# A change to a kernel

A Trainium2 kernel in raw Bass. Each change is traced through the code before it is run; then its result is given, and at the end why.

## The inputs

From the reference program:

~~~python
kernel_name = 'mk_gnn_resnorm_d2_gnn_r8_07e23e'
~~~

The reference program's inputs, by name, type and shape:

~~~text
x: float32 [6250, 128]
src: int32 [100000]
dst: int32 [100000]
edge_attr_16: float32 [100000, 16]
L0_gnn_Wl: float32 [3, 128, 128]
L0_gnn_bl: float32 [3, 128]
L0_gnn_Wr: float32 [3, 128, 128]
L1_gnn_Wf: float32 [128, 272]
L1_gnn_bf: float32 [128]
L1_gnn_Ws: float32 [128, 272]
L1_gnn_bs: float32 [128]
L1_gnn_bn_gamma: float32 [128]
L1_gnn_bn_beta: float32 [128]
L1_gnn_ln_gamma: float32 [128]
L1_gnn_ln_beta: float32 [128]
~~~

## The kernel

This version passes the check below. Parts that the changes do not touch are left out, as marked.

~~~python
import concourse.bass as bass
from concourse import mybir
from concourse.alu_op_type import AluOpType as ALU
from contextlib import ExitStack
P = 128
N = 6250
E = 100000
F = 128
ED = 16
NW = -(-N // P)
NP = NW * P
NT = -(-E // P)
EP = NT * P
G = 4
UB = 16
GB = UB // G
NS = -(-(NT + NW - 1) // UB) * UB
NG = NS // G
NC = -(-NS // P)
CW = 7
NCH = NW // CW
FA = F + 1
PAD = 1 << 20
EPS = 1e-5
assert NW == CW * NCH and EP == P * NT
def build_gnn(nc, x, xT, src, dst, ea, eaT, w0, bl, blT, w1, we, b1, bn, out):
    f32, i32, bf16 = mybir.dt.float32, mybir.dt.int32, mybir.dt.bfloat16
    ACT = mybir.ActivationFunctionType
    X = mybir.AxisListType.X
    ctx = ExitStack()
    with ctx:
        def sb(name, shape, dt=f32):
            return ctx.enter_context(nc.sbuf_tensor(name, shape, dt))
        def sem(name):
            return ctx.enter_context(nc.semaphore(name))
        def dram(name, shape, dt=f32):
            return nc.dram_tensor(name, shape, dt).ap()
        def every_partition(row, n):
            return bass.AP(row.tensor, row.offset, [[0, P], [1, n]])
        y_dram = dram("y_dram", (NP, F))
        q_dram = dram("q_dram", (NP, 2 * F))
        dst_sorted = dram("dst_sorted", (NT, P), i32)
        src_sorted = dram("src_sorted", (NT, P), i32)
        eaT_sorted = dram("eaT_sorted", (ED, EP))
        regs_dram = dram("regs_dram", (3, NC * P), i32)
        fb_dst = dram("fb_dst", (EP, 1), i32)
        fb_src = dram("fb_src", (EP, 1), i32)
        fb_ea = dram("fb_ea", (EP, ED))
        x_sb = sb("x_sb", [P, NW * F])
        acc = sb("acc", [P, NW * FA])
        pq = sb("pq", [P, NW * 2 * F])
        r_off = NW * F
        res = pq[:, r_off:2 * r_off]
        dlo = sb("dlo", [P, NC * P])
        srcs = sb("srcs", [P, NC * P], i32)
        regs = sb("regs", [1, 3 * NC * P], i32)
        xT_sb = acc[:, 0:NW * F]
        zero = sb("zero", [P, 1])
        iota = sb("iota", [P, P])
        ident = sb("ident", [P, P])
        ones = sb("ones", [P, P])
        mask = sb("mask", [P, P])
        w0_sb = sb("w0_sb", [P, 3, 2 * F])
        w1_sb = sb("w1_sb", [P, 4 * F])
        we_sb = sb("we_sb", [ED, 2 * F])
        blT_sb = sb("blT_sb", [P, 3])
        bl2 = sb("bl2", [P, F])
        b1_sb = sb("b1_sb", [P, 2 * F])
        bn_sb = sb("bn_sb", [P, 4, F])
        inv = sb("inv", [P, NW])
        cnt = sb("cnt", [P, NW])
        gath = sb("gath", [P, UB, 2 * F])
        msg = gath[:, :, 0:FA]
        qg = gath[:, :, :].rearrange("p (g t) f -> p g t f", t=G)
        idx = sb("idx", [P, UB], i32)
# ... lines 76 to 78 left out
        Y_STAGE, Q_STAGE = 1792, 1792
        oh4 = work[:, 3584:4096].rearrange("p (u f) -> p u f", f=P)
        tmp = work[:, 3584:4480].rearrange("p (u f) -> p u f", f=F)
        tmp2 = work[:, 4480:5376].rearrange("p (u f) -> p u f", f=F)
        x1c = work[:, 5376:6272].rearrange("p (u f) -> p u f", f=F)
        oh = work[:, 0:2048].rearrange("p (g t f) -> p g t f", g=GB, t=G)
        ohT = work[:, 2048:3072].rearrange("p (g t f) -> p g t f", g=2, t=G)
        pre = work[:, 3072:5120].rearrange("p (g t f) -> p g t f", g=2, t=G)
        lg = work[:, 5120:7168].rearrange("p (g t f) -> p g t f", g=2, t=G)
        sg = work[:, 7168:7680].rearrange("p (t f) -> p t f", t=G)
        sp_ = work[:, 7680:8192].rearrange("p (t f) -> p t f", t=G)
        mm = work[:, 8192:9216].rearrange("p (g t f) -> p g t f", g=2, t=G)
        ea_sb = sb("ea_sb", [ED, UB, P])
        mean = sb("mean", [P, F])
        bscale = sb("bscale", [P, F])
        small = sb("small", [P, 4, F])
        st6 = sb("st6", [P, CW, 6])
        mv = sb("mv", [P, CW, 2])
        ve = sb("ve", [P, CW])
        rs = sb("rs", [P, CW])
        rt = sb("rt", [P, CW])
        nm = sb("nm", [P, CW])
# ... lines 101 to 107 left out
        def part(n, dt=f32):
            v = pq[:, at[0]:at[0] + n]
            at[0] += n
            return v if dt == f32 else v.bitcast(dt)
        d_nat = part(NT + 1, i32)
        d_f = part(NT + 1)
        junk = part(NT)
        d_win = work[:, 5376:5376 + NT // 2].bitcast(bf16)
        d_rows = part(NC * P, i32)
        s_rows = part(NC * P, i32)
        d_rowsf = part(NC * P)
        s_rowsf = part(NC * P)
        assert at[0] <= r_off
        NB = NW + 1
        sch = sb("sch", [P, 20, 52])
        schi = sb("schi", [P, 4, 52], i32)
        kcol = sb("kcol", [P, NC])
        tki = sb("tki", [P, NC], i32)
        tabf = sb("tabf", [P, 3, NC])
        tabi = sb("tabi", [P, 3, NC], i32)
        flag = sb("flag", [P, 1], i32)
        tri = sb("tri", [P, P])
        fd = sb("fd", [P, 1], i32)
# ... lines 131 to 138 left out
        ps = ctx.enter_context(nc.psum_tensor("ps", [P, 8, 512], f32))
        ps_prod = ps[:, 0:4, :].rearrange("p b (h f) -> p (b h) f", h=2)
        ps_tr = ps[:, 4:8, :].rearrange("p b (h f) -> p (b h) f", h=4)
        ps_pre = ps[:, 0:4, :].rearrange("p (g b) (h f) -> p g (b h) f", g=2, h=2)
        ps_ohT = ps[:, 4:6, :].rearrange("p g (t f) -> p g t f", t=G)
        ps_agg = ps[:, 6:8, :].rearrange("p g (t f) -> p g t f", t=G)
        names = """const loads dnat w0_in xT_first xT_rest y_written products dve cnt S
            tki tab tab_back idx_given idx_sorted ea_sorted rows rowsf rows_tr dlo_ready srcs_ready
            fl f_onehot f_rank f_pos f_scattered f_done
            idx_ready onehots tiles_added tiles_summed h_ready h_transposed h_copied
            prod_act prod_dve var_z rs_z coef_z x1_ready x1_tr x1_copied x1_prod p_done q_staged q_written x_kept acc_clear
            qi oh1 oh_tr oh_copied pre_ready added absd expd logd diffd sigd spd msgd agg
            agg_added bn_sum bn_sq sq_ready sq_used cen_ready bv_var bv_rs
            passed y_free q_free o_free f_free h_scaled var_a rs_a coef_a normed_a a_used var_b rs_b coef_b o_ready o_written ones_col"""
        s = {n: sem("s_" + n) for n in names.split()}
        s_msg = [sem(f"s_msg{u}") for u in range(UB)]
        s_qg = [sem(f"s_qg{g}") for g in range(GB)]
        s_ea = [sem(f"s_ea{g}") for g in range(GB)]
        LOADS = 8
        FROM_ONE = ("products", "prod_act", "prod_dve", "h_copied", "x1_copied", "x1_prod", "h_transposed", "x1_tr", "x_kept", "o_ready", "spd", "msgd", "diffd", "y_free", "o_free", "f_free")
        block = ctx.enter_context(nc.Block())
        def alone(engine):
            engine.sem_inc(s["passed"], 1)
        PAIRS = [(0, 1), (2, 3), (4, 5), (6,)]
        QUADS = [(0, 1, 2, 3), (4, 5, 6)]
        XT_PARTS = [(0, 2), (2, NCH)]
        P_BANKS = (0, 1, 6, 7)
        def y_staged(slot, w=0, n=CW):
            return work[:, bass.ds(slot * (CW * F) + (Y_STAGE + w * F), n * F)].rearrange("p (u f) -> p u f", f=F)
        def q_staged(slot, w=0, n=CW):
            return work[:, bass.ds(slot * (CW * 2 * F) + (Q_STAGE + w * 2 * F), n * 2 * F)]\
                .rearrange("p (u f) -> p u f", f=2 * F)
        def chunk(t, it, n):
            return t[:, bass.ds(it * (CW * n), CW * n)].rearrange("p (u f) -> p u f", f=n)
        @block.sync
        def _(sp):
# ... lines 175 to 182 left out
            for part_, (c0, c1) in zip(("xT_first", "xT_rest"), XT_PARTS):
                sp.dma_start(xT_sb[:, c0 * CW * P:c1 * CW * P], xT[:, c0 * CW * P:c1 * CW * P]).then_inc(s[part_], 16)
            d2 = dst[0:EP].rearrange("(t e) -> t e", e=P)
            s2 = src[0:EP].rearrange("(t e) -> t e", e=P)
            sp.dma_start(dst_sorted, d2).then_inc(s["idx_given"], 16)
            sp.dma_start(src_sorted, s2).then_inc(s["idx_given"], 16)
            with sp.Fori(0, NCH) as it:
                sp.wait_ge(s["prod_act"], (it + 1) * 2 + 1)
                sp.dma_start(y_dram[bass.ds(it * (CW * P), CW * P), :].rearrange("(u p) f -> p u f", p=P),
                             y_staged(it % 2)).then_inc(s["y_written"], 16)
                sp.wait_ge(s["y_written"], (it + 1) * 16)
                sp.sem_inc(s["y_free"], 1)
            sp.wait_ge(s["tki"], 1)
            unsorted = sp.value_load(flag[0:1, 0:1], min_val=0, max_val=P)
            with sp.If(unsorted > 0):
                with sp.Fori(0, NT) as t:
                    sp.wait_ge(s["f_free"], t + 1)
                    with nc.allow_non_contiguous_dma(reason="a column of indices"):
                        sp.dma_start(fd[:, :], dst[bass.ds(t * P, P)].rearrange("(e o) -> e o", o=1)).then_inc(s["fl"], 16)
# ... lines 202 to 207 left out
                with nc.allow_non_contiguous_dma(reason="edge attributes transposed"):
                    for h in range(2):
                        sp.dma_start(eaT_sorted[:, h * EP // 2:(h + 1) * EP // 2],
                                     fb_ea[h * EP // 2:(h + 1) * EP // 2, :].rearrange("e k -> k e"))\
                            .then_inc(s["ea_sorted"], 16)
            sp.wait_ge(s["tab"], 1)
            with nc.allow_non_contiguous_dma(reason="the schedule, transposed"):
# ... lines 215 to 218 left out
            with sp.If(unsorted < 1):
                sp.wait_ge(s["rows"], 2 * NC * 16)
                for h in range(2):
                    sp.dma_start(eaT_sorted[:, h * EP // 2:(h + 1) * EP // 2],
                                 eaT[:, h * EP // 2:(h + 1) * EP // 2]).then_inc(s["ea_sorted"], 16)
            with sp.Fori(0, 2) as layer:
                with sp.Fori(0, NCH) as it:
                    sp.wait_ge(s["prod_act"], ((layer + 1) * NCH + it + 1) * 2 + 1)
                    sp.wait_ge(s["prod_dve"], ((layer + 1) * NCH + it + 1) * 2 + 1)
                    sp.dma_start(y_dram[bass.ds(it * (CW * P), CW * P), :].rearrange("(u p) f -> p u f", p=P),
                                 y_staged(it % 2)).then_inc(s["y_written"], 16)
                    sp.wait_ge(s["y_written"], ((layer + 1) * NCH + it + 1) * 16)
                    sp.sem_inc(s["y_free"], 1)
            with sp.Fori(0, NCH) as it:
                sp.wait_ge(s["q_staged"], (it + 1) * 4 + 2)
                sp.dma_start(q_dram[bass.ds(it * (CW * P), CW * P), :].rearrange("(u p) f -> p u f", p=P),
                             q_staged(it % 2)).then_inc(s["q_written"], 16)
                sp.wait_ge(s["q_written"], (it + 1) * 16)
                sp.sem_inc(s["q_free"], 1)
            sp.wait_ge(s["ea_sorted"], 32)
            tile_regs = [sp.alloc_register(f"sp_tile{u}") for u in range(UB)]
            with sp.Fori(0, NG // GB) as m:
                sp.reg_load(tile_regs, regs[0:1, bass.ds(m * UB + 2 * NC * P, UB)])
                cols = [sp.snap(r, min_val=0, max_val=EP - P) for r in tile_regs]
                for g in range(GB):
                    sp.wait_ge(s["pre_ready"], m * GB + g + 1)
                    alone(sp)
                    for t in range(G):
                        sp.dma_start(ea_sb[:, g * G + t, :], eaT_sorted[:, bass.ds(cols[g * G + t], P)])\
                            .then_inc(s_ea[g], 16)
            full = N // P // CW * CW
            with sp.Fori(0, NCH - 1) as it:
                sp.wait_ge(s["o_ready"], it + 1 + 1)
                sp.dma_start(out[bass.ds(it * (CW * P), CW * P), :].rearrange("(u p) f -> p u f", p=P), hr)\
                    .then_inc(s["o_written"], 16)
                sp.wait_ge(s["o_written"], (it + 1) * 16)
                sp.sem_inc(s["o_free"], 1)
            sp.wait_ge(s["o_ready"], NCH + 1)
            last = (NCH - 1) * CW * P
            nfull = (N - last) // P
# ... lines 259 to 264 left out
        def _(pool):
# ... lines 266 to 271 left out
            gp.iota(iota[:, :], pattern=[[1, P]], base=0, channel_multiplier=0,
                    allow_small_or_imprecise_dtypes=True).then_inc(s["const"], 1)
            gp.iota(kcol[:, :], pattern=[[P, NC]], base=0, channel_multiplier=1,
                    allow_small_or_imprecise_dtypes=True).then_inc(s["const"], 1)
            pool.wait_ge(s["const"], 6)
            gp.affine_select(out=ident[:, :], in_=ident[:, :], compare_op=ALU.not_equal, fill=1.0, base=0,
# ... lines 278 to 293 left out
                    pool.sem_inc(s["f_free"], 1)
# ... lines 295 to 300 left out
            def sage_gathers(layer):
                pool.wait_ge(s["y_written"], (layer + 1) * (NCH * 16))
                alone(pool)
                with pool.Fori(0, NS // UB) as it:
                    for half in range(2):
                        pool.wait_ge(s["idx_ready"], layer * (2 * NS // UB) + it * 2 + half + 1)
                        alone(pool)
                        for u in range(half * UB // 2, (half + 1) * UB // 2):
                            pool.indirect_dma_start(
                                msg[:, u, 0:F], None, y_dram,
                                bass.IndirectOffsetOnAxis(ap=idx[:, u:u + 1], axis=0)).then_inc(s_msg[u], 16)
# ... lines 312 to 316 left out
                gp.tensor_copy(chunk(x_sb, it, F), x1c).then_inc(s["x_kept"], 1)
# ... lines 318 to 344 left out
        def _(pe):
# ... lines 346 to 377 left out
            def sage_sums(layer):
                with pe.Fori(0, NS // UB) as it:
                    for u in range(UB):
                        step = layer * NS + it * UB + u
                        pe.wait_ge(s_msg[u], layer * (NS // UB * 16) + (it + 1) * 16)
                        pe.wait_ge(s["onehots"], step + 1)
                        pe.wait_ge(s["tiles_added"], step + 1)
                        te.matmul(ps[:, u % 4, 0:FA], lhsT=oh4[:, u % 4, :], rhs=msg[:, u, :],
                                  start=True, stop=True).then_inc(s["tiles_summed"], 1)
            def sage_layer(layer):
                sage_sums(layer)
                pe.wait_ge(s["tiles_added"], (layer + 1) * NS + 4)
                alone(pe)
                with pe.Fori(0, NCH) as it:
                    c = layer * NCH + it
                    for k, wins in enumerate(QUADS):
                        pe.wait_ge(s["h_ready"], c * CW + wins[-1] + 1)
                        pe.wait_ge(s["h_copied"], c * 2 + 1)
                        for u in wins:
                            last = te.transpose(ps_tr[:, u, :], hr[:, u, :], ident[:, :])
                        last.then_inc(s["h_transposed"], 1)
                    for b, wins in enumerate(PAIRS):
                        pe.wait_ge(s["h_copied"], c * 2 + b // 2 + 1 + 1)
                        pe.wait_ge(s["prod_dve"] if b % 2 else s["prod_act"], (c + NCH) * 2 + 1)
                        for u in wins:
                            last = te.matmul(ps_prod[:, u, :], lhsT=hT[:, u, :],
                                             rhs=w0_sb[:, bass.ds(layer + 1, 1), :].rearrange("p a n -> p (a n)"),
                                             start=True, stop=True)
                        last.then_inc(s["products"], 1)
            with pe.Fori(0, 2) as layer:
                sage_layer(layer)
            sage_sums(2)
            pe.wait_ge(s["tiles_added"], 3 * NS + 4)
            with pe.Fori(0, NCH) as it:
                pe.wait_ge(s["x1_ready"], it + 1)
                pe.wait_ge(s["x1_copied"], it * 2 + 1)
                for wins in QUADS:
                    for u in wins:
                        last = te.transpose(ps_tr[:, u, :], x1c[:, u, :], ident[:, :])
                    last.then_inc(s["x1_tr"], 1)
                for b, wins in enumerate(PAIRS):
                    pe.wait_ge(s["x1_copied"], it * 2 + b // 2 + 1 + 1)
                    pe.wait_ge(s["p_done"], it * 4 + b + 1)
                    pe.wait_ge(s["q_staged"], it * 4 + b + 1)
                    for h in range(2):
                        for u in wins:
                            last = te.matmul(ps[:, 2 + b % 2 if h else P_BANKS[b], u % 2 * 2 * F:(u % 2 + 1) * 2 * F],
                                             lhsT=hT[:, u, :],
                                             rhs=w1_sb[:, h * 2 * F:(h + 1) * 2 * F], start=True, stop=True)
                    last.then_inc(s["x1_prod"], 1)
            pe.wait_ge(s["p_done"], NCH * 4 + 4)
            pe.wait_ge(s["q_staged"], NCH * 4 + 2)
            w_regs = [pe.alloc_register(f"pe_w{u}") for u in range(UB)]
            def load_windows(first):
                pe.reg_load(w_regs, regs[0:1, bass.ds(first + NC * P, UB)])
                return [pe.snap(r, min_val=0, max_val=(NW - 1) * 2 * F) for r in w_regs]
            def ok(g):
                return not isinstance(g, int) or 0 <= g < NG
            def conv_step(j, slot, m, wins, shift):
                g = j - 1
                if ok(g):
                    pe.wait_ge(s["oh_copied"], g + 3)
                    pe.wait_ge(s_ea[(slot - 1) % GB], ((g // GB if isinstance(g, int) else m - (1 if slot == 0 else 0)) + 1) * 64)
                    pe.wait_ge(s["added"], g + 3)
                    for t in range(G):
                        o = ps_pre[:, (slot - 1) % 2, t, :]
                        te.matmul(o, lhsT=ohT[:, (slot - 1) % 2, t, :],
                                  rhs=pq[:, bass.ds(wins[(slot - shift) * G + t], 2 * F)],
                                  start=True, stop=False)
                        last = te.matmul(o, lhsT=ea_sb[:, (slot - 1) % GB * G + t, :], rhs=we_sb[:, :],
                                         start=False, stop=True)
                    last.then_inc(s["pre_ready"], 1)
                if ok(j):
                    pe.wait_ge(s["oh1"], j + 1)
                    pe.wait_ge(s["oh_copied"], j + 1)
                    for t in range(G):
                        last = te.transpose(ps_ohT[:, slot % 2, t, :], oh[:, slot, t, :], ident[:, :])
                    last.then_inc(s["oh_tr"], 1)
                g = j - 3
                if ok(g):
                    pe.wait_ge(s["msgd"], g + 1 + 1)
                    pe.wait_ge(s["agg_added"], g * G + G)
                    for t in range(G):
# ... lines 461 to 471 left out
            for j in range(NG, NG + GB):
                conv_step(j, j % GB, NG // GB, wins, 0)
            pe.wait_ge(s["agg_added"], NS + 8)
            a3 = acc[:, :].rearrange("p (w f) -> p w f", f=FA)
            for w in range(0, NW, 4):
# ... lines 477 to 487 left out
        def _(act):
# ... lines 489 to 493 left out
            act.dma_start(w1_sb[:, :], w1).then_inc(s["loads"], 16)
            act.dma_start(we_sb[:, :], we).then_inc(s["loads"], 16)
            half = NW // 2 * P
            xv = x.rearrange("(w p) f -> p w f", p=P)
# ... lines 498 to 500 left out
            def first_products(it):
                act.wait_ge(s["products"], (it + 1) * 4 + 1)
                sc.copy(y_staged(it % 2), ps_prod[:, 0:CW, 0:F]).then_inc(s["prod_act"], 2)
                sc.copy(chunk(res, it, F), ps_prod[:, 0:CW, F:2 * F]).then_inc(s["prod_dve"], 2)
            first_products(0)
            with act.Fori(1, NCH) as it:
                act.wait_ge(s["y_free"], it)
                first_products(it)
            act.wait_ge(s["rows_tr"], 1)
            act.wait_ge(s["loads"], LOADS * 16)
            sc.copy(dlo[:, :], ps_tr[:, 0:NC, :].rearrange("p c e -> p (c e)")).then_inc(s["dlo_ready"], 1)
            act.wait_ge(s["srcs_ready"], 1)
            def sage_indices(layer):
                with act.Fori(0, NS // UB) as it:
                    for half in range(2):
                        at_ = it * UB + half * (UB // 2)
                        act.wait_ge(s["tiles_summed"], layer * NS + at_ + UB // 2)
                        sc.copy(idx[:, half * UB // 2:(half + 1) * UB // 2], srcs[:, bass.ds(at_, UB // 2)])\
                            .then_inc(s["idx_ready"], 1)
            with act.Fori(0, 2) as layer:
                sage_indices(layer)
                with act.Fori(0, NCH) as it:
                    c = layer * NCH + it
                    act.wait_ge(s["products"], (c + NCH) * 4 + 1)
                    for k, wins in enumerate(QUADS):
                        act.wait_ge(s["h_transposed"], c * 2 + k + 1 + 1)
                        alone(act)
                        sc.activation(hT[:, wins[0]:wins[-1] + 1, :], ps_tr[:, wins[0]:wins[-1] + 1, :], ACT.Relu,
                                      bias=blT_sb[:, bass.ds(layer, 1)]).then_inc(s["h_copied"], 1)
                    act.wait_ge(s["y_free"], c + NCH)
                    for b in (0, 2):
                        act.wait_ge(s["products"], (c + NCH) * 4 + b + 1 + 1)
                        w, n = PAIRS[b][0], len(PAIRS[b])
                        sc.copy(y_staged(it % 2, w, n), ps_prod[:, w:w + n, 0:F])
                        sc.copy(res[:, bass.ds(it * (CW * F) + w * F, n * F)].rearrange("p (u f) -> p u f", f=F),
                                ps_prod[:, w:w + n, F:2 * F]).then_inc(s["prod_act"], 1)
            sage_indices(2)
            act.preload_act_table_set("natural_log_exp_and_others")
            def inverse_deviation(k, n, ve_, rs_, used):
                act.wait_ge(s["var_" + k], n + 1)
                if not isinstance(n, int) or n > 0:
                    act.wait_ge(s[used[0]], n + used[1])
                sc.activation(rs_[:, :], ve_[:, :], ACT.Ln).then_inc(s["rs_" + k], 1)
                act.wait_ge(s["rs_" + k], n * 2 + 1)
                sc.activation(rs_[:, :], rs_[:, :], ACT.Exp, scale=-0.5).then_inc(s["rs_" + k], 1)
            def apply_norm(out_, in_, rs_, nm_):
                for u in range(CW):
                    last = sc.activation(out_[:, u, :], in_[:, u, :], ACT.Identity, bias=nm_[:, u:u + 1],
                                         scale=rs_[:, u:u + 1])
                return last
            def norm_x1(it):
                inverse_deviation("z", it, ve, rs, ("x1_ready", 0))
                act.wait_ge(s["coef_z"], it + 1)
                act.wait_ge(s["x_kept"], it + 1)
                act.wait_ge(s["x1_tr"], it * 2 + 1)
                apply_norm(x1c, hr, rs, nm).then_inc(s["x1_ready"], 1)
            def copy_q(it, last):
                act.wait_ge(s["x1_prod"], it * 4 + 1)
                for k, wins in enumerate(QUADS):
                    act.wait_ge(s["x1_tr"], it * 2 + k + 1 + 1)
                    sc.copy(hT[:, wins[0]:wins[-1] + 1, :], ps_tr[:, wins[0]:wins[-1] + 1, :]).then_inc(s["x1_copied"], 1)
                act.wait_ge(s["q_free"], it + 1)
                for b, wins in enumerate(PAIRS):
                    n = len(wins)
                    if b == 2 and not last:
                        norm_x1(it + 1)
                    act.wait_ge(s["x1_prod"], it * 4 + b + 1 + 1)
                    sc.copy(q_staged(it % 2, wins[0], n),
                            ps[:, 2 + b % 2, 0:n * 2 * F].rearrange("p (u f) -> p u f", f=2 * F)).then_inc(s["q_staged"], 1)
# ... lines 570 to 573 left out
            def ok(g):
                return not isinstance(g, int) or 0 <= g < NG
            def indices(g, slot):
                act.wait_ge(s["added"], g + 1)
                sc.copy(idx[:, slot * G:(slot + 1) * G], srcs[:, bass.ds(g * G, G)]).then_inc(s["qi"], 1)
            def conv_step(j, slot):
                g = j - 2
                if ok(g):
                    act.wait_ge(s["added"], g + 5)
                    if not isinstance(g, int) or g >= 1:
                        act.wait_ge(s["spd"], g)
                    log_ = lg[:, slot % 2, :, :]
                    sc.activation(log_, pre[:, slot % 2, :, :], ACT.Abs).then_inc(s["absd"], 1)
                if ok(j - 3):
                    act.wait_ge(s["diffd"], j - 3 + 2)
                    sc.activation(sg, sg, ACT.Exp).then_inc(s["sigd"], 1)
                if ok(g):
                    act.wait_ge(s["absd"], g + 1)
                    sc.activation(log_, log_, ACT.Exp, scale=-1.0).then_inc(s["expd"], 1)
                    act.wait_ge(s["expd"], g + 1)
                    sc.activation(log_, log_, ACT.Ln, bias=1.0).then_inc(s["logd"], 1)
                if ok(j + 2) and ok(j):
                    indices(j + 2, (slot + 2) % GB)
# ... lines 597 to 644 left out
        def _(dve):
# ... lines 646 to 648 left out
            def link(ins):
                chain[0] += 1
                ins.then_inc(s["dve"], 1)
                dve.wait_ge(s["dve"], base_chain[0] + chain[0])
            def in_loop(i, per_turn, before):
                base_chain[0] = before + i * per_turn
                chain[0] = 0
            S0, S_, AF, BF, NE, NN, ONE, C50, D50, DD, IND, KR, TK, WK, W128, JK = range(16)
            def row(r, a=0, b=NB):
                return sch[:, r, a:b]
# ... lines 659 to 707 left out
            with dve.If(unsorted > 0):
                with dve.Fori(0, NT) as t:
# ... lines 710 to 726 left out
                    v.tensor_copy(fpos[:, :], fcol[:, 2:3]).then_inc(s["f_pos"], 1)
            dve.wait_ge(s["products"], NCH * 4 + 1)
            v.memset(acc[:, :], 0.0).then_inc(s["acc_clear"], 1)
            dve.wait_ge(s["rows"], 2 * NC * 16)
# ... lines 731 to 736 left out
            dve.wait_ge(s["dlo_ready"], 1)
            dve.wait_ge(s["tab_back"], 64)
            dve.wait_ge(s["acc_clear"], 1)
            dve.wait_ge(s["loads"], LOADS * 16)
            w_regs = [dve.alloc_register(f"dve_w{u}") for u in range(UB)]
            a3 = acc[:, :].rearrange("p (w f) -> p w f", f=FA)
            def load_windows(first):
                dve.reg_load(w_regs, regs[0:1, bass.ds(first, UB)])
                return [dve.snap(r, min_val=0, max_val=(NW - 1) * FA) for r in w_regs]
            def sage_adds(layer):
                with dve.Fori(0, NS // UB) as it:
                    wins = load_windows(it * UB)
                    first = layer * NS + it * UB
                    def onehot(u):
                        dve.wait_ge(s["tiles_summed"], first + u + 13)
                        v.tensor_scalar(oh4[:, u % 4, :], iota[:, :], dlo[:, bass.ds(it * UB + u, 1)], None,
                                        ALU.is_equal).then_inc(s["onehots"], 1)
                    onehot(0)
                    onehot(1)
                    for u in range(UB):
                        if u + 2 < UB:
                            onehot(u + 2)
                        dve.wait_ge(s["tiles_summed"], first + u + 17)
                        dve.wait_ge(s["tiles_added"], first + u + 4)
                        a = acc[:, bass.ds(wins[u], FA)]
                        v.tensor_tensor(a, a, ps[:, u % 4, 0:FA], ALU.add).then_inc(s["tiles_added"], 1)
            def inverse_counts(layer):
                dve.wait_ge(s["tiles_added"], (layer + 1) * NS + 4)
                link(v.tensor_scalar(cnt[:, :], a3[:, :, F], 1.0, None, ALU.max))
                link(v.reciprocal(inv[:, :], cnt[:, :]))
                alone(dve)
            n_links = chain[0]
            with dve.Fori(0, 2) as layer:
                in_loop(layer, 2, n_links)
                sage_adds(layer)
                inverse_counts(layer)
                dve.wait_ge(s["prod_act"], (layer + 1) * (NCH * 2) + 1)
                dve.wait_ge(s["prod_dve"], (layer + 1) * (NCH * 2) + 1)
                alone(dve)
                def new_h(it):
                    c = layer * NCH + it
                    dve.wait_ge(s["h_transposed"], c * 2 + 1)
                    for u in range(CW):
                        w = it * CW + u
                        v.scalar_tensor_tensor(
                            out=hr[:, u, :], in0=acc[:, bass.ds(w * FA, F)], scalar=inv[:, bass.ds(w, 1)],
                            in1=res[:, bass.ds(w * F, F)], op0=ALU.mult, op1=ALU.add).then_inc(s["h_ready"], 1)
                    dve.wait_ge(s["h_ready"], (c + 1) * CW)
                    v.tensor_copy(acc[:, bass.ds(it * (CW * FA), CW * FA)], zero[:, :].to_broadcast([P, CW * FA]))\
                        .then_inc(s["acc_clear"], 1)
                def copy_products(it):
                    c = layer * NCH + it
                    dve.wait_ge(s["y_free"], c + NCH)
                    for b in (1, 3):
                        dve.wait_ge(s["products"], (c + NCH) * 4 + b + 1 + 1)
                        w, n = PAIRS[b][0], len(PAIRS[b])
                        v.tensor_copy(y_staged(it % 2, w, n), ps_prod[:, w:w + n, 0:F])
                        v.tensor_copy(res[:, bass.ds(it * (CW * F) + w * F, n * F)].rearrange("p (u f) -> p u f", f=F),
                                      ps_prod[:, w:w + n, F:2 * F]).then_inc(s["prod_dve"], 1)
                new_h(0)
                with dve.Fori(1, NCH) as it:
                    new_h(it)
                    copy_products(it - 1)
                copy_products(NCH - 1)
                dve.wait_ge(s["acc_clear"], (layer + 1) * NCH + 1)
            n_links += 4
            in_loop(0, 0, n_links)
            link(v.tensor_tensor(x_sb[:, :].rearrange("p (u f) -> p u f", f=F),
                                 x_sb[:, :].rearrange("p (u f) -> p u f", f=F),
                                 bl2[:, :].unsqueeze(1).to_broadcast([P, NW, F]), ALU.add))
            sage_adds(2)
            inverse_counts(2)
            dve.wait_ge(s["prod_act"], 3 * NCH * 2 + 1)
            dve.wait_ge(s["prod_dve"], 3 * NCH * 2 + 1)
            n_links += 3
            def statistics(k, src_, st, mv_, ve_):
                for u in range(CW):
                    last = v.bn_stats(st[:, u, :], src_[:, u, :])
                link(last)
                alone(dve)
                for u in range(CW):
                    last = v.bn_aggr(mv_[:, u, :], st[:, u, :])
                link(last)
                v.tensor_scalar(ve_[:, :], mv_[:, :, 1], EPS, None, ALU.add).then_inc(s["var_" + k], 1)
            def coefficients(k, n, mv_, ve_, rs_, nm_):
                dve.wait_ge(s["var_" + k], n + 1)
                dve.wait_ge(s["rs_" + k], (n + 1) * 2)
                newton(rs_[:, :], ve_[:, :], rt[:, :])
                v.scalar_tensor_tensor(out=nm_[:, :], in0=mv_[:, :, 0], scalar=-1.0, in1=rs_[:, :], op0=ALU.mult,
                                       op1=ALU.mult).then_inc(s["coef_" + k], 1)
            def newton(y, var_, t):
                link(v.tensor_tensor(t, y, y, ALU.mult))
                link(v.tensor_tensor(t, t, var_, ALU.mult))
                link(v.tensor_scalar(t, t, -0.5, 1.5, ALU.mult, ALU.add))
                link(v.tensor_tensor(y, y, t, ALU.mult))
            per = 8
            def new_x1(it):
                in_loop(it, per, n_links)
                if not isinstance(it, int) or it > 1:
                    add_b1(it - 2)
                if not isinstance(it, int) or it > 0:
                    dve.wait_ge(s["x1_ready"], it)
                for u in range(CW):
                    w = it * CW + u
                    last = v.scalar_tensor_tensor(
                        out=hr[:, u, :], in0=acc[:, bass.ds(w * FA, F)], scalar=inv[:, bass.ds(w, 1)],
                        in1=res[:, bass.ds(w * F, F)], op0=ALU.mult, op1=ALU.add)
                link(last)
                link(v.tensor_tensor(hr, hr, chunk(x_sb, it, F), ALU.add))
                statistics("z", hr, st6, mv, ve)
                coefficients("z", it, mv, ve, rs, nm)
                v.tensor_copy(acc[:, bass.ds(it * (CW * FA), CW * FA)], zero[:, :].to_broadcast([P, CW * FA]))\
                    .then_inc(s["acc_clear"], 1)
                assert chain[0] == per, chain[0]
            def add_b1(it):
                for b, wins in enumerate(PAIRS):
                    n = len(wins)
                    dve.wait_ge(s["x1_prod"], it * 4 + b + 1 + 1)
                    v.tensor_tensor(
                        pq[:, bass.ds(it * (CW * 2 * F) + wins[0] * 2 * F, n * 2 * F)].rearrange("p (u f) -> p u f", u=n),
                        ps[:, P_BANKS[b], 0:n * 2 * F].rearrange("p (u f) -> p u f", u=n),
                        b1_sb[:, :].unsqueeze(1).to_broadcast([P, n, 2 * F]), ALU.add).then_inc(s["p_done"], 1)
            new_x1(0)
            new_x1(1)
            with dve.Fori(2, NCH) as it:
                new_x1(it)
            add_b1(NCH - 2)
            add_b1(NCH - 1)
            n_links += per * NCH
            dve.wait_ge(s["acc_clear"], 3 * NCH + 1)
            dve.wait_ge(s["x_kept"], NCH + 1)
            dve.wait_ge(s["q_written"], NCH * 16)
            def ok(g):
                return not isinstance(g, int) or 0 <= g < NG
            def conv_step(j, slot, m, wins):
                def add_sum(t):
                    g = j - 4
                    if ok(g):
                        if t == 0:
                            dve.wait_ge(s["agg"], g + 5)
                        dve.wait_ge(s["agg_added"], g * G + t + 8)
                        a = acc[:, bass.ds(wins[slot * G + t], F)]
                        v.tensor_tensor(a, a, ps_agg[:, slot % 2, t, :], ALU.add).then_inc(s["agg_added"], 1)
                g = j - 2
                if ok(g):
# ... lines 882 to 884 left out
                    if not isinstance(g, int) or g >= 1:
                        dve.wait_ge(s["spd"], g)
                        dve.wait_ge(s["diffd"], g)
                    v.tensor_tensor(pre[:, slot % 2, :, :], ps_pre[:, slot % 2, :, :], qg[:, (slot - 2) % GB, :, :],
                                    ALU.add).then_inc(s["added"], 1)
# ... lines 890 to 892 left out
                if ok(g):
                    dve.wait_ge(s["logd"], g + 1)
                    dve.wait_ge(s["msgd"], g + 1)
                    v.scalar_tensor_tensor(out=sg, in0=pre_[:, :, 0:F], scalar=0.0, in1=log_[:, :, 0:F],
                                           op0=ALU.min, op1=ALU.subtract).then_inc(s["diffd"], 1)
                add_sum(1)
                if ok(g):
                    v.scalar_tensor_tensor(out=sp_, in0=pre_[:, :, F:2 * F], scalar=0.0, in1=log_[:, :, F:2 * F],
                                           op0=ALU.max, op1=ALU.add).then_inc(s["spd"], 1)
                add_sum(2)
                if ok(j):
# ... lines 904 to 908 left out
                if ok(g):
                    dve.wait_ge(s["sigd"], g + 1)
                    dve.wait_ge(s["spd"], g + 2)
                    dve.wait_ge(s["agg"], g + 3)
                    v.tensor_tensor(mm[:, (slot - 3) % 2, :, :], sg, sp_, ALU.mult).then_inc(s["msgd"], 1)
            for j in range(GB):
                conv_step(j, j, 0, None)
# ... lines 916 to 930 left out
            NQ = -(-NW // 4)
# ... lines 932 to 968 left out
_INS = ["x", "xT", "src", "dst", "ea", "eaT", "w0", "bl", "blT", "w1", "we", "b1", "bn"]
def kernel(**inputs):
# ... lines 971 to 975 left out
    def padded(v, n, fill=0):
        return np.concatenate([v, np.full((n - v.shape[0],) + v.shape[1:], fill, v.dtype)])
# ... lines 978 to 993 left out
    for name in _INS:
        v = np.ascontiguousarray(arrays[name])
        ins[f"in_{name}"] = v
        args.append(nc.dram_tensor(f"in_{name}", v.shape, mybir.dt.from_np(v.dtype), kind="ExternalInput").ap())
    out = nc.dram_tensor("out", (N, F), mybir.dt.from_np(np.dtype(f)), kind="ExternalOutput").ap()
# ... lines 999 to 1002 left out
~~~

## The check

Each version is built for the chip and then run in the instruction-level simulator with its race detector on. The run must end, and the outputs must be finite and agree with the reference within bounds. A version can fail by a data race, a semaphore race, a deadlock, NaN or inf, wrong values, a read of memory that it has not written, or a refusal by the build. The simulator fills memory that was never written with NaN and refuses most reads of bytes that still belong to an earlier tile.

## Change 1, to the kernel above

~~~diff
--- before.py
+++ after.py
@@ -20,8 +20,12 @@
 CW = 7
 NCH = NW // CW
 FA = F + 1
+EA_TURNS = 46
+EA_C = EP * ED // P // EA_TURNS
+EA_GROUPS = [(0, 0), (0, 1), (0, 2), (1, 0), (1, 1), (1, 2), (2, 0), (2, 1)]
 PAD = 1 << 20
 EPS = 1e-5
+assert EP * ED == P * EA_TURNS * EA_C and EA_TURNS < NS // UB
 assert NW == CW * NCH and EP == P * NT
 def build_gnn(nc, x, xT, src, dst, ea, eaT, w0, bl, blT, w1, we, b1, bn, out):
     f32, i32, bf16 = mybir.dt.float32, mybir.dt.int32, mybir.dt.bfloat16
@@ -42,6 +46,7 @@
         dst_sorted = dram("dst_sorted", (NT, P), i32)
         src_sorted = dram("src_sorted", (NT, P), i32)
         eaT_sorted = dram("eaT_sorted", (ED, EP))
+        ea_parts = dram("ea_parts", (len(EA_GROUPS) * ED, EP), bf16)
         regs_dram = dram("regs_dram", (3, NC * P), i32)
         fb_dst = dram("fb_dst", (EP, 1), i32)
         fb_src = dram("fb_src", (EP, 1), i32)
@@ -63,6 +68,8 @@
         w0_sb = sb("w0_sb", [P, 3, 2 * F])
         w1_sb = sb("w1_sb", [P, 4 * F])
         we_sb = sb("we_sb", [ED, 2 * F])
+        we_part = sb("we_part", [ED, 3, 2 * F], bf16)
+        we_rows = sb("we_rows", [P, 2 * F], bf16)
         blT_sb = sb("blT_sb", [P, 3])
         bl2 = sb("bl2", [P, F])
         b1_sb = sb("b1_sb", [P, 2 * F])
@@ -88,7 +95,7 @@
         sg = work[:, 7168:7680].rearrange("p (t f) -> p t f", t=G)
         sp_ = work[:, 7680:8192].rearrange("p (t f) -> p t f", t=G)
         mm = work[:, 8192:9216].rearrange("p (g t f) -> p g t f", g=2, t=G)
-        ea_sb = sb("ea_sb", [ED, UB, P])
+        ea_sb = sb("ea_sb", [P, UB, P], bf16)
         mean = sb("mean", [P, F])
         bscale = sb("bscale", [P, F])
         small = sb("small", [P, 4, F])
@@ -118,6 +125,9 @@
         d_rowsf = part(NC * P)
         s_rowsf = part(NC * P)
         assert at[0] <= r_off
+        ea_part = [pq[:, 1024 + k * EA_C // 2:1024 + (k + 1) * EA_C // 2].bitcast(bf16) for k in range(3)]
+        def ea_chunk(n):
+            return pq[:, bass.ds(n % 2 * EA_C, EA_C)]
         NB = NW + 1
         sch = sb("sch", [P, 20, 52])
         schi = sb("schi", [P, 4, 52], i32)
@@ -147,6 +157,7 @@
             fl f_onehot f_rank f_pos f_scattered f_done
             idx_ready onehots tiles_added tiles_summed h_ready h_transposed h_copied
             prod_act prod_dve var_z rs_z coef_z x1_ready x1_tr x1_copied x1_prod p_done q_staged q_written x_kept acc_clear
+            ea_in ea_1 ea_r1 ea_2 ea_r2 ea_3 ea_written ea_free we_split we_in
             qi oh1 oh_tr oh_copied pre_ready added absd expd logd diffd sigd spd msgd agg
             agg_added bn_sum bn_sq sq_ready sq_used cen_ready bv_var bv_rs
             passed y_free q_free o_free f_free h_scaled var_a rs_a coef_a normed_a a_used var_b rs_b coef_b o_ready o_written ones_col"""
@@ -155,7 +166,7 @@
         s_qg = [sem(f"s_qg{g}") for g in range(GB)]
         s_ea = [sem(f"s_ea{g}") for g in range(GB)]
         LOADS = 8
-        FROM_ONE = ("products", "prod_act", "prod_dve", "h_copied", "x1_copied", "x1_prod", "h_transposed", "x1_tr", "x_kept", "o_ready", "spd", "msgd", "diffd", "y_free", "o_free", "f_free")
+        FROM_ONE = ("products", "prod_act", "prod_dve", "h_copied", "x1_copied", "x1_prod", "h_transposed", "x1_tr", "x_kept", "o_ready", "ea_free", "spd", "msgd", "diffd", "y_free", "o_free", "f_free")
         block = ctx.enter_context(nc.Block())
         def alone(engine):
             engine.sem_inc(s["passed"], 1)
@@ -229,13 +240,36 @@
                                  y_staged(it % 2)).then_inc(s["y_written"], 16)
                     sp.wait_ge(s["y_written"], ((layer + 1) * NCH + it + 1) * 16)
                     sp.sem_inc(s["y_free"], 1)
+            sp.wait_ge(s["we_split"], 1)
+            for k, (_, part_) in enumerate(EA_GROUPS):
+                sp.dma_start(we_rows[k * ED:(k + 1) * ED, :], we_part[:, part_, :]).then_inc(s["we_in"], 16)
+            sp.wait_ge(s["ea_sorted"], 32)
+            ea_flat = eaT_sorted.rearrange("k e -> (k e)").rearrange("(p c) -> p c", p=P)
+            parts_flat = ea_parts.rearrange("(g k) e -> g (k e)", k=ED).rearrange("g (p c) -> g p c", p=P)
+            for n in range(2):
+                sp.dma_start(ea_chunk(n), ea_flat[:, n * EA_C:(n + 1) * EA_C]).then_inc(s["ea_in"], 16)
+                sp.wait_ge(s["ea_in"], (n + 1) * 16)
+            def store_parts(n):
+                for part_, ready in enumerate(("ea_1", "ea_2", "ea_3")):
+                    sp.wait_ge(s[ready], n + 1)
+                    for k, (mine, _) in enumerate(EA_GROUPS):
+                        if mine == part_:
+                            sp.dma_start(parts_flat[k, :, bass.ds(n * EA_C, EA_C)], ea_part[part_])\
+                                .then_inc(s["ea_written"], 16)
+                sp.wait_ge(s["ea_written"], (n + 1) * (16 * len(EA_GROUPS)))
+                sp.sem_inc(s["ea_free"], 1)
+            with sp.Fori(0, EA_TURNS - 2) as n:
+                store_parts(n)
+                sp.dma_start(ea_chunk(n), ea_flat[:, bass.ds((n + 2) * EA_C, EA_C)]).then_inc(s["ea_in"], 16)
+                sp.wait_ge(s["ea_in"], (n + 3) * 16)
+            store_parts(EA_TURNS - 2)
+            store_parts(EA_TURNS - 1)
             with sp.Fori(0, NCH) as it:
                 sp.wait_ge(s["q_staged"], (it + 1) * 4 + 2)
                 sp.dma_start(q_dram[bass.ds(it * (CW * P), CW * P), :].rearrange("(u p) f -> p u f", p=P),
                              q_staged(it % 2)).then_inc(s["q_written"], 16)
                 sp.wait_ge(s["q_written"], (it + 1) * 16)
                 sp.sem_inc(s["q_free"], 1)
-            sp.wait_ge(s["ea_sorted"], 32)
             tile_regs = [sp.alloc_register(f"sp_tile{u}") for u in range(UB)]
             with sp.Fori(0, NG // GB) as m:
                 sp.reg_load(tile_regs, regs[0:1, bass.ds(m * UB + 2 * NC * P, UB)])
@@ -244,7 +278,7 @@
                     sp.wait_ge(s["pre_ready"], m * GB + g + 1)
                     alone(sp)
                     for t in range(G):
-                        sp.dma_start(ea_sb[:, g * G + t, :], eaT_sorted[:, bass.ds(cols[g * G + t], P)])\
+                        sp.dma_start(ea_sb[:, g * G + t, :], ea_parts[:, bass.ds(cols[g * G + t], P)])\
                             .then_inc(s_ea[g], 16)
             full = N // P // CW * CW
             with sp.Fori(0, NCH - 1) as it:
@@ -425,6 +459,7 @@
                                              lhsT=hT[:, u, :],
                                              rhs=w1_sb[:, h * 2 * F:(h + 1) * 2 * F], start=True, stop=True)
                     last.then_inc(s["x1_prod"], 1)
+            pe.wait_ge(s["we_in"], 16 * len(EA_GROUPS))
             pe.wait_ge(s["p_done"], NCH * 4 + 4)
             pe.wait_ge(s["q_staged"], NCH * 4 + 2)
             w_regs = [pe.alloc_register(f"pe_w{u}") for u in range(UB)]
@@ -444,7 +479,7 @@
                         te.matmul(o, lhsT=ohT[:, (slot - 1) % 2, t, :],
                                   rhs=pq[:, bass.ds(wins[(slot - shift) * G + t], 2 * F)],
                                   start=True, stop=False)
-                        last = te.matmul(o, lhsT=ea_sb[:, (slot - 1) % GB * G + t, :], rhs=we_sb[:, :],
+                        last = te.matmul(o, lhsT=ea_sb[:, (slot - 1) % GB * G + t, :], rhs=we_rows[:, :],
                                          start=False, stop=True)
                     last.then_inc(s["pre_ready"], 1)
                 if ok(j):
@@ -510,13 +545,26 @@
             act.wait_ge(s["loads"], LOADS * 16)
             sc.copy(dlo[:, :], ps_tr[:, 0:NC, :].rearrange("p c e -> p (c e)")).then_inc(s["dlo_ready"], 1)
             act.wait_ge(s["srcs_ready"], 1)
-            def sage_indices(layer):
-                with act.Fori(0, NS // UB) as it:
+            def ea_first_part(n):
+                act.wait_ge(s["ea_in"], (n + 1) * 16)
+                act.wait_ge(s["ea_free"], n + 1)
+                alone(act)
+                sc.copy(ea_part[0], ea_chunk(n)).then_inc(s["ea_1"], 1)
+            def ea_next_part(n, k):
+                act.wait_ge(s[f"ea_r{k}"], n + 1)
+                alone(act)
+                sc.copy(ea_part[k], ea_chunk(n)).then_inc(s[f"ea_{k + 1}"], 1)
+            def sage_indices(layer, a=0, b=NS // UB, first_part=False, other_parts=False):
+                with act.Fori(a, b) as it:
                     for half in range(2):
                         at_ = it * UB + half * (UB // 2)
                         act.wait_ge(s["tiles_summed"], layer * NS + at_ + UB // 2)
                         sc.copy(idx[:, half * UB // 2:(half + 1) * UB // 2], srcs[:, bass.ds(at_, UB // 2)])\
                             .then_inc(s["idx_ready"], 1)
+                        if other_parts:
+                            ea_next_part(it - 1, half + 1)
+                    if first_part:
+                        ea_first_part(it)
             with act.Fori(0, 2) as layer:
                 sage_indices(layer)
                 with act.Fori(0, NCH) as it:
@@ -534,7 +582,10 @@
                         sc.copy(y_staged(it % 2, w, n), ps_prod[:, w:w + n, 0:F])
                         sc.copy(res[:, bass.ds(it * (CW * F) + w * F, n * F)].rearrange("p (u f) -> p u f", f=F),
                                 ps_prod[:, w:w + n, F:2 * F]).then_inc(s["prod_act"], 1)
-            sage_indices(2)
+            sage_indices(2, 0, 1, first_part=True)
+            sage_indices(2, 1, EA_TURNS, first_part=True, other_parts=True)
+            sage_indices(2, EA_TURNS, EA_TURNS + 1, other_parts=True)
+            sage_indices(2, EA_TURNS + 1)
             act.preload_act_table_set("natural_log_exp_and_others")
             def inverse_deviation(k, n, ve_, rs_, used):
                 act.wait_ge(s["var_" + k], n + 1)
@@ -743,8 +794,12 @@
             def load_windows(first):
                 dve.reg_load(w_regs, regs[0:1, bass.ds(first, UB)])
                 return [dve.snap(r, min_val=0, max_val=(NW - 1) * FA) for r in w_regs]
-            def sage_adds(layer):
-                with dve.Fori(0, NS // UB) as it:
+            def ea_rest(n, k):
+                dve.wait_ge(s[f"ea_{k}"], n + 1)
+                alone(dve)
+                v.tensor_tensor(ea_chunk(n), ea_chunk(n), ea_part[k - 1], ALU.subtract).then_inc(s[f"ea_r{k}"], 1)
+            def sage_adds(layer, a=0, b=NS // UB, split=False):
+                with dve.Fori(a, b) as it:
                     wins = load_windows(it * UB)
                     first = layer * NS + it * UB
                     def onehot(u):
@@ -760,6 +815,8 @@
                         dve.wait_ge(s["tiles_added"], first + u + 4)
                         a = acc[:, bass.ds(wins[u], FA)]
                         v.tensor_tensor(a, a, ps[:, u % 4, 0:FA], ALU.add).then_inc(s["tiles_added"], 1)
+                        if split and u % (UB // 2) == UB // 2 - 1:
+                            ea_rest(it, u // (UB // 2) + 1)
             def inverse_counts(layer):
                 dve.wait_ge(s["tiles_added"], (layer + 1) * NS + 4)
                 link(v.tensor_scalar(cnt[:, :], a3[:, :, F], 1.0, None, ALU.max))
@@ -804,11 +861,18 @@
             link(v.tensor_tensor(x_sb[:, :].rearrange("p (u f) -> p u f", f=F),
                                  x_sb[:, :].rearrange("p (u f) -> p u f", f=F),
                                  bl2[:, :].unsqueeze(1).to_broadcast([P, NW, F]), ALU.add))
-            sage_adds(2)
+            for k in range(3):
+                last = v.tensor_copy(we_part[:, k, :], we_sb[:, :])
+                if k < 2:
+                    link(last)
+                    link(v.tensor_tensor(we_sb[:, :], we_sb[:, :], we_part[:, k, :], ALU.subtract))
+            last.then_inc(s["we_split"], 1)
+            sage_adds(2, 0, EA_TURNS, split=True)
+            sage_adds(2, EA_TURNS)
             inverse_counts(2)
             dve.wait_ge(s["prod_act"], 3 * NCH * 2 + 1)
             dve.wait_ge(s["prod_dve"], 3 * NCH * 2 + 1)
-            n_links += 3
+            n_links += 7
             def statistics(k, src_, st, mv_, ve_):
                 for u in range(CW):
                     last = v.bn_stats(st[:, u, :], src_[:, u, :])
~~~

### Trace

1. The diff in order.
- Constants: `EA_TURNS=46`, `EA_C`, eight `EA_GROUPS`, an assert.
- DRAM `ea_parts` [128, EP] bf16; SBUF `we_part`, `we_rows`; `ea_sb` becomes [128,16,128] bf16.
- `ea_part` and `ea_chunk` are views of the low half of `pq`.
- Ten semaphores; `ea_free` joins FROM_ONE.
- SP: weight rows, two chunk loads, `store_parts` loops; the `ea_sorted` wait moves up; edge loads read `ea_parts`.
- PE: `we_in` wait; the edge matmul uses `we_rows`.
- ACT: `ea_first_part` and `ea_next_part` in the third SAGE layer.
- DVE: `ea_rest` in `sage_adds`, the weight split, `n_links += 7`.

2. Shapes. NW=49, NCH=7, NT=782, EP=100096, NS=832, NS//UB=52. EP*ED/P = 12512 = 46*272, so EA_C=272 and 46<52; the assert holds. Chunks occupy `pq` columns 0:272 and 272:544. Parts occupy 1024:1160, 1160:1296 and 1296:1432, each 272 bf16. `res` starts at 6272, so it is untouched. Per partition, `ea_sb` drops from 8192 to 4096 bytes, `we_part` adds 1536 and `we_rows` 512: net less space.

3. Weight split. The k=0 copy is linked, its subtraction linked, then the same for k=1; the k=2 copy increments only `we_split`. That is four links, and 3+4=7 matches `n_links += 7`. `we_sb` was loaded under the DVE's `LOADS * 16` wait. SP waits `we_split` ≥ 1, copies eight groups of 16 rows, and PE waits `we_in` ≥ 128, the full total. All 128 rows of `we_rows` are written.

4. Operands. The edge matmul has both operands bf16 with K=128, output 256 fp32 columns in one bank, accumulated by `start=False` after the fp32 matmul. The groups keep eight of nine products of three-part splits, omitting only (2,2), the smallest. Conversions run on ACT and DVE; every DMA has equal dtypes on both sides, so no cast falls on SP. Values look sound.

5. Does the pipeline deadlock? `tiles_summed` starts at 16, as the DVE wait `first + u + 17` after one sum shows. ACT turn 0 waits for 8 and 16, then `ea_first_part(0)` needs `ea_in` ≥ 16 and `ea_free` ≥ 1 (base 1). DVE turn 0, u=7: `ea_rest(0,1)` needs `ea_1` ≥ 1. ACT turn 1, half 0 waits for 24, i.e. eight tiles summed, then takes `ea_r1` and raises `ea_2`. DVE at u=15 needs `ea_2` ≥ 1, then raises `ea_r2`. ACT turn 1, half 1 waits for 32; PE can sum tile 15 because `onehot(15)` is issued before add 13. It raises `ea_3`. SP stores and raises `ea_free` to 2, which `ea_first_part(1)` needs. Closed.

6. Middle and last trips. Turn 20: part 0 is rewritten after `ea_free` ≥ 21, so stores 0 to 19 are complete. Chunk 22 is loaded over slot 0 after `store_parts(20)`, whose `ea_3` wait covers ACT's last read and, through `ea_r2`, the DVE's. The last first part is n=45, needing `ea_free` ≥ 46, i.e. stores 0 to 44. ACT turn 46 makes parts 1 and 2 of n=45. `store_parts(44)` and `store_parts(45)` run outside the loop, and loads reach n=45. Counts agree.

7. Semaphores. The eight stores of one turn share `ea_written`, and SP waits for (n+1)*128, every increment outstanding. The Trainium skill's DMA page warns about smaller targets with several DMAs in flight; here only the full sum is used. `ea_in` has one DMA in flight at a time. No ambiguous wait is found.

8. DRAM. `eaT_sorted` is complete at `ea_sorted` ≥ 32 in either branch. All `ea_parts` stores complete on SP before its edge reads. Columns end at EP-P+128=EP. In bounds.

9. What reuses the low half of `pq` next? `add_b1(it)` writes `pq[it*1792 + wins[0]*256 ...]`. For it=0, b=2 (`wins` = (4, 5)) it writes columns 1024:1536, covering all three parts. Is this ordered after the SP DMAs of `store_parts(45)`, which read 1024:1432?

10. Following the DVE. After `sage_adds(2, EA_TURNS)` come the `prod_act` and `prod_dve` waits (values from layer 1), then `new_x1(0)`, `new_x1(1)`, and in `new_x1(2)` `add_b1(0)`. Its only wait is `x1_prod` ≥ b+2. No wait on `ea_written` or `ea_free` appears on the DVE.

11. Could PE carry the order? For it=0 it waits `x1_ready`, `x1_copied`, `p_done` and `q_staged`. Its new `we_in` wait stands after the whole x1 loop, and `we_in` rises before any part is stored. No order arises.

12. Could ACT? Its last `ea_free` wait is ≥ 46, which excludes store 45. `copy_q(0)` waits `q_free` ≥ 1. SP raises `q_free` only after `q_staged` ≥ 6, which needs chunk 0's copies that follow this very wait. The passing code would deadlock unless `q_free` has a starting value of at least 1, so that wait does not depend on SP's new position. `norm_x1(1)` adds only `x_kept`, `x1_tr`, `var_z` and `coef_z`. The left-out lines of `last_norms` do not bear on this chunk.

13. Could Pool? Its layer-2 gathers wait for `y_written`, raised by SP before the part stores, and for `idx_ready` from ACT. Neither shows store 45 finished. The DVE's `q_written` wait does follow SP's stores, but it stands after all `add_b1` calls.

14. The chunk areas separately: `add_b1(0)` with b=0 writes 0:512, over part of chunk 45 in 272:544. That chunk's load was awaited by ACT, and ACT's final read precedes its later `idx_ready` and `x1_ready` increments on a strict FIFO engine. That pair is ordered; the DMA reads of the part buffers are not.

15. Weighing. Counts, shapes, space, precision and liveness close. One pair stays open on every schedule: SP's DMA reads of `ea_part` for n=45 against the DVE write of `pq` columns 1024:1536 in `add_b1(0)`. About five SAGE turns and two chunks of normalisation separate them in time, so values would probably be right, but elapsed time is not an ordering. The forecast is a data race on `pq`.

Verdict before the run: it fails with a data race (chance of passing: 22 in 100).

### Result

The version failed with a data race.

~~~text
RaceCondition: Single-core race (core 0)
WRITE(pq) without proper synchronization with prior op READ(pq) that updates s_ea_written to 5808, but this WRITE only waited on s_ea_written >= 5760. The prior op is SDMA packets on HWDGE queue of SP (qSPDynamicHW) engines 0,1,2,3,4,5,6,7,8,9,10,11,12,13,14,15 (#449 on engine 0).
Prior Instruction I-329 :  SP DMACopy out=[dt.bfloat16@ea_parts_set+3215312:[[12512, 128], [1, 272]]] in=[dt.bfloat16@pq_set+2048:[[25088, 128], [1, 272]]] queue=qSPDynamicHW mode=Copy oob_is_err=True cce_op=AluOpType.bypass single_packet=False ant_dge_precooked=True  update:S[s_ea_written]+=16
Current Instruction I-4382 : DVE TensorTensor out=[dt.float32@pq_set:R[DVE_tmp_4387][[12544, 128], [1, 512]]] in=[dt.float32@ps_set+3072:[[4096, 128], [1, 512]], dt.float32@b1_sb_set:[[256, 128], [0, 2], [1, 256]]] op=AluOpType.add  update:S[s_p_done]++1
~~~

## Trying a fix

Steps 9 to 15 found it. The read of `pq` at bf16 offset 2048, column 1024, is turn 45's third store of `ea_part[0]`: 45*128 + 48 = 5808. The write from `ps` offset 3072, bank 6, is `add_b1` with b=2. DVE needs the full 46*128 = 5888.

~~~diff
--- before.py
+++ after.py
@@ -923,4 +923,5 @@
             new_x1(0)
             new_x1(1)
+            dve.wait_ge(s["ea_written"], EA_TURNS * 16 * len(EA_GROUPS))
             with dve.Fori(2, NCH) as it:
                 new_x1(it)
~~~

The new wait stands before the first `add_b1` and asks for every increment of `ea_written`, so all part stores have been read out; SP issues them after `ea_3`, so the conversions are covered too. SP needs only `sage_adds` turns and ACT turn 46, all earlier in their streams, so no cycle closes. The link count is unchanged. What remains is a later fault in the edge step, such as values, that this race hid. Chance of passing: 88 in 100.

The patched version passed the check.

The run confirms that waiting for all 5888 increments closes the pair, in the simulator; the patched version was not run on a chip. It is a cure. It gives up the overlap of the last stores with the b=0 and b=1 adds of `add_b1(0)`. PE could wait instead before its first x1 products (not run). "SP issues them after `ea_3`" holds only for the two `ea_part[2]` stores; the full count covers the others.

## Why change 1 failed

The rule comes from the message, and the Trainium skill's DMA page agrees: completion is shown only by the full semaphore count. Before the change no printed line read those columns of `pq` by DMA so late, so the adds needed no such wait. A chip has the same missing order and could store overwritten parts (not run).

The trace in hindsight. The forecast of the failure was right, and steps 9 to 12 decided it. Two details are loose, and neither changes the forecast. Step 12 says that `norm_x1(1)` adds only four waits, but `inverse_deviation` also waits on `x1_ready` and `rs_z`; neither shows store 45 finished. Step 11 says that `we_in` rises before any part is stored, but does not say why, as SP never waits on `we_in`; it still proves nothing about the stores. Step 12 inferred the starting value of `q_free`, whose setting is left out; the reported bound of 5760 fits that inference. The pass of the patched version also supports steps 3 to 8 on counts, liveness and values in the simulator.

To carry over. When a change stages DMA sources in a buffer that a later phase overwrites, check that the overwriting engine's waits cover the last turn's stores, directly or through another engine; a wait that guards reuse inside the loop proves only the turns before it.
